# A change to a kernel

A Trainium2 kernel in raw Bass. Each change is traced through the code before it is run; then its result is given, and at the end why.

## The inputs

From the reference program:

~~~python
kernel_name = 'mk_gnn_preln_d4_gnn_r16_04ef42'
~~~

The reference program's inputs, by name, type and shape:

~~~text
x: float32 [3125, 64]
src: int32 [100000]
dst: int32 [100000]
edge_attr_64: float32 [100000, 64]
L0_gnn_Wl: float32 [64, 64]
L0_gnn_Wr: float32 [64, 64]
L0_gnn_att: float32 [1, 4, 16]
L0_gnn_W1: float32 [64, 128]
L0_gnn_b1: float32 [64]
L0_gnn_W2: float32 [64, 64]
L0_gnn_b2: float32 [64]
L1_gnn_W1: float32 [192, 64]
L1_gnn_b1: float32 [64]
L1_gnn_W2: float32 [192, 64]
L1_gnn_b2: float32 [64]
L2_gnn_W: float32 [64, 128]
L2_gnn_b: float32 [64]
L3_gnn_W_att: float32 [64, 512]
L3_gnn_att_src: float32 [8, 64]
L3_gnn_att_dst: float32 [8, 64]
L3_gnn_bias_att: float32 [64]
L3_gnn_W1: float32 [64, 128]
L3_gnn_b1: float32 [128]
L3_gnn_W2: float32 [128, 64]
L3_gnn_b2: float32 [64]
L3_gnn_ln1_g: float32 [64]
L3_gnn_ln1_b: float32 [64]
L3_gnn_ln2_g: float32 [64]
L3_gnn_ln2_b: float32 [64]
~~~

## The kernel

This version passes the check below. Parts that the changes do not touch are left out, as marked.

~~~python
import concourse.bass as bass
from concourse import mybir
from contextlib import ExitStack
import numpy as np
N, D, E = 3125, 64, 100000
P = 128
NC = -(-N // P)
NF = N // P
NR = N - NF * P
NP = NC * P
EP = 125
EC = E // EP
GT = 8
NG = E // (GT * P) + NC
NT = NG * GT
# ... lines 16 to 19 left out
REC = D + 2
EPS, SLOPE = 1e-5, 0.2
PM, DENC = 256, 448
VA = 4
BIG = 1e30
H0, H3 = 4, 8
NA = {H0: 2, H3: 4}
def build(nc, t, out):
    F, I, U, BF = mybir.dt.float32, mybir.dt.int32, mybir.dt.uint32, mybir.dt.bfloat16
    ALU, ACT, AX = mybir.AluOpType, mybir.ActivationFunctionType, mybir.AxisListType.X
    ctx = ExitStack()
    with ctx:
        def sb(name, shape, dt=F):
            return ctx.enter_context(nc.sbuf_tensor(name, shape, dt))
# ... lines 34 to 37 left out
        rec = nc.dram_tensor("rec_dram", (P * NT, REC), F).ap()
        recv = rec.rearrange("(p t) f -> p t f", p=P)
        slist = nc.dram_tensor("slist_dram", (P * NT, 2), F).ap()
        slv = slist.rearrange("(p t) f -> p t f", p=P)
# ... lines 42 to 47 stand in the diff
        triinc = sb("triinc", [P, P])
# ... lines 49 to 55 stand in the diff
        def cols(k, dt=F):
            v = arena[0:EP, k * EC:(k + 1) * EC]
            return v if dt == F else v.bitcast(dt)
# ... lines 59 to 70 left out
        V3 = sb("V3", [P, GT, H3, D])
        V3f = V3[:].rearrange("p t h d -> p (t h d)")
        at = [H3 * D]
        def under_V3(parts, *shape):
            size = int(np.prod(shape))
            at[0] += size
            names = "abc"[:len(shape)]
            return V3f[0:parts, at[0] - size:at[0]].rearrange(f"p ({' '.join(names)}) -> p {' '.join(names)}", **dict(zip(names, shape)))
        slraw = under_V3(P, NT, 2)
        blank = under_V3(P, GT, REC)
        recst = V3f[0:EP, at[0]:at[0] + 2 * GT * REC].rearrange("p (q t f) -> p q t f", q=2, t=GT)
# ... lines 82 to 84 left out
        tcol = sb("tcol", [NC, 2])
        t128 = sb("t128", [NC, 2, EP])
        endc = sb("endc", [NC, 2])
# ... lines 88 to 97 stand in the diff
        work = sb("work", [P, GT, D])
        sc = sb("sc", [P, 2, GT * H3])
        rem = sb("rem", [P, GT * H3])
        part = sb("part", [P, 2, GT, 3, H3], BF)
        sT = sb("sT", [3 * H3, 2, GT * P], BF)
        sel0 = sb("sel0", [3 * H0, H0, P], BF)
        sel3 = sb("sel3", [3 * H3, H3, P], BF)
        mx = sb("mx", [P, 2, H3])
        mn = sb("mn", [P, 2, H3])
# ... lines 107 to 113 stand in the diff
        AS = sb("AS", [P, NC, 2 * H3])
        Dn, AD = (arena2[:, k * NC * H3:(k + 1) * NC * H3] for k in range(2))
        rden, es = (arena2[:, k * NC * H3:(k + 1) * NC * H3].rearrange("p (c h) -> p c h", h=H3) for k in (2, 3))
        b1c0 = sb("b1c0", [D, 1]); b1c3 = sb("b1c3", [2 * D, 1])
        st = sb("st", [P, 4, NC])
# ... lines 119 to 131 left out
        A0 = arena2[:, 3328 + NC * D:3328 + NC * D + NC * H0 * (D // H0 + 1)]
# ... lines 133 to 141 left out
        watt = V3[0:D, 0].rearrange("p h d -> p (h d)")
# ... lines 143 to 148 left out
        acc = ps("acc", [P, 4 * 512])
        accw = ps("accw", [P, 512])
        pu = ps("pu", [P, 512])
        pt = ps("pt", [P, 1024])
        ptb = pt[:, 0:512].bitcast(BF)
# ... lines 154 to 161 stand in the diff
        S = {x: sem("s_" + x) for x in names}
        attr_v = t["edge_attr_64"].rearrange("(p j) d -> p j d", p=EP)
        block = ctx.enter_context(nc.Block())
        def turns_before(r):
# ... lines 166 to 175 left out
        def after(eng, which, val):
            if not (isinstance(val, int) and val <= 0):
                eng.wait_ge(which, val)
# ... lines 179 to 186 left out
        def pipe(eng, n, step):
            def at(i, t, all_in=False):
                step(*[Group(i, t + d) if all_in or 0 <= 4 * i + t + d < n else None for d in (1, 0, -1)])
            turns = (n - 1) // 4
            for t in range(-1, 4):
                at(0, t)
            with eng.Fori(1, turns) as i:
                for t in range(4):
                    at(i, t, True)
# ... lines 196 to 198 left out
        def _(sp):
            sp.dma_start(key_i[0], t["dst"].rearrange("(p j) -> p j", p=EP)).then_inc(S["keys"], 16)
# ... lines 201 to 204 left out
            at = 0
            for name, wd in (("L0_gnn_Wl", D), ("L0_gnn_Wr", D), ("L0_gnn_W1", 2 * D), ("L0_gnn_W2", D), ("L2_gnn_W", 2 * D)):
                sp.dma_start(wraw[:, at:at + wd], t[name]).then_inc(S["wts"], 16)
                at += wd
            for k in range(2):
# ... lines 210 to 213 left out
                sp.dma_start(attsd[:, k, :], t["L3_gnn_att_" + ("src", "dst")[k]].rearrange("h c -> (h c)").unsqueeze(0)
                             .to_broadcast([D, H3 * D])).then_inc(S["wts"], 16)
# ... lines 216 to 218 left out
            sp.dma_start(attb[:], t["L0_gnn_att"].rearrange("o h d -> o (h d)").to_broadcast([P, D])).then_inc(S["wts"], 16)
            for k, name in enumerate(("L0_gnn_b2", "L1_gnn_b1", "L1_gnn_b2", "L2_gnn_b", "L3_gnn_b2")):
                sp.dma_start(bias[:, k, :], t[name].unsqueeze(0)).then_inc(S["wts"], 16)
            for k, name in enumerate(("L3_gnn_bias_att", "L3_gnn_ln1_g", "L3_gnn_ln1_b", "L3_gnn_ln2_g", "L3_gnn_ln2_b")):
                sp.dma_start(lnb[:, k, :], t[name].unsqueeze(0).to_broadcast([P, D])).then_inc(S["wts"], 16)
            sp.dma_start(b1c0[:], t["L0_gnn_b1"].unsqueeze(1)).then_inc(S["wts"], 16)
            sp.dma_start(b1c3[:], t["L3_gnn_b1"].unsqueeze(1)).then_inc(S["wts"], 16)
            sp.wait_ge(S["blank"], 4)
            for k in range(2):
                sp.dma_start(recv[:, k * NT // 2:(k + 1) * NT // 2, :].rearrange("p (a b) f -> p a (b f)", b=GT),
                             blank[:].rearrange("p b f -> p (b f)").unsqueeze(1).to_broadcast([P, NG // 2, GT * REC])).then_inc(S["fill"], 16)
            sp.dma_start(slv, slraw[:]).then_inc(S["fill"], 16)
            def attrs(i, q, first):
                if not first:
                    sp.wait_ge(S[f"scat{q}"], i * 16 * GT)
                sp.dma_start(recst[:, q, :, 0:D], attr_v[:, bass.ds(i * 16 + q * 8, GT), :]).then_inc(S[f"attr{q}"], 16)
# ... lines 235 to 237 left out
            def recs(i, q, first):
                if not first:
                    sp.wait_ge(S["rmm"], i * 2 + q - 1)
                sp.dma_start(G[:, q, :, 0:REC], recv[:, bass.ds(i * 16 + q * 8, GT), :]).then_inc(S[f"rld{q}"], 16)
# ... lines 242 to 245 left out
            def table(k, n, src):
                sp.wait_ge(S["tsrc"], n)
                sp.dma_start(tab[k].rearrange("(c p) d -> p c d", p=P), src).then_inc(S["tb"], 16)
            def stage_gathers(x, n, R0):
                def body(a):
                    after(sp, S[f"{x}g{a.r}"], (R0[a.r] + a.turn) * 16 * GT)
                    sp.dma_start(jst[:, a.r, :], jidx[:, bass.ds(a.g * GT, GT)]).then_inc(S[f"{x}j{a.r}"], 16)
                quads(sp, n, body)
            table(0, 1, GR)
            sp.wait_ge(S["jdone"], 1)
# ... lines 256 to 266 left out
        def _(gp):
            gp.iota(iota_i[:], [[1, P]], base=0, channel_multiplier=0).then_inc(S["iota"], 1)
# ... lines 269 to 291 left out
            def hold(sem_, val, count):
                gp.wait_ge(S["pd"], count)
                gp.wait_ge(sem_, val)
                nc.gpsimd.tensor_tensor(pdum[:, 1:2], pdum[:, 0:1], pdum[:, 0:1], ALU.add).then_inc(S["pd"], 1)
# ... lines 296 to 309 left out
            def gather(x, n, R0, k, wd, freed):
                gp.wait_ge(S["tb"], 16 * (k + 1))
                def body(a):
                    hold(S[f"{x}j{a.r}"], (R0[a.r] + a.turn + 1) * 16, held[0] + a.g * 2)
                    which, val = freed(a)
                    if isinstance(val, int) and val <= 0:
                        which, val = S[f"{x}j{a.r}"], 16
                    hold(which, val, held[0] + a.g * 2 + 1)
                    for j in range(GT):
                        gp.indirect_dma_start(G[:, a.r, j, 0:wd], None, tab[k][:, :],
                                              bass.IndirectOffsetOnAxis(ap=jst[:, a.r, j:j + 1], axis=0)).then_inc(S[f"{x}g{a.r}"], 16)
# ... lines 321 to 327 left out
        def _(act):
            A = nc.scalar
            act.wait_ge(S["wtp"], 1)
            A.copy(WT[0:D, :, :], pt[0:D, 0:5 * D].rearrange("p (k d) -> p k d", d=D)).then_inc(S["wtc"], 1)
            for k in (2, 4):
                A.copy(WT[D:2 * D, k, :], pt[D:2 * D, k * D:(k + 1) * D]).then_inc(S["wtc"], 1)
            ntc, nln = [0], [0]
            def transposed(K, dst=None):
                for b in range(-(-NC // 4)):
# ... lines 337 to 339 left out
                    A.copy((T if dst is None else dst)[0:K, b * 512:b * 512 + m], pt[0:K, bank:bank + m]).then_inc(S["tc"], 1)
                    ntc[0] += 1
            def sqrt_():
                nln[0] += 1
                act.wait_ge(S["lnv"], nln[0])
                A.activation(st[:, 2, :], st[:, 1, :], ACT.Sqrt).then_inc(S["lns"], 1)
            def ff_up(n0, func, K, b1):
                for g in range(8):
                    act.wait_ge(S["up"], n0 + g + 1)
                    A.activation(T2[0:K, g * 400:(g + 1) * 400], (pu, accw)[g % 2][0:K, 0:400], func, bias=b1[:]).then_inc(S["upc"], 1)
# ... lines 350 to 352 left out
            def stage(i, q, first):
                c = bass.ds(i * 16 + q * 8, GT)
                if not first:
                    act.wait_ge(S[f"scat{q}"], i * 16 * GT)
                nc.scalar.copy(recst[:, q, :, D:D + 1], idf[1][:, c].unsqueeze(2)).then_inc(S["recst"], 1)
                nc.scalar.copy(recst[:, q, :, D + 1:D + 2], lof[0][:, c].unsqueeze(2)).then_inc(S["recst"], 1)
                nc.scalar.copy(rowst[:, q, :], rowidx[0][:, c]).then_inc(S["recst"], 1)
# ... lines 360 to 362 left out
            def stage_s(i, q, first):
                c = bass.ds(i * 16 + q * 8, GT)
                if not first:
                    act.wait_ge(S[f"sscat{q}"], i * 16 * GT)
                nc.scalar.copy(sst[:, q, :, 0:1], idf[0][:, c].unsqueeze(2)).then_inc(S["sst"], 1)
                nc.scalar.copy(sst[:, q, :, 1:2], lof[1][:, c].unsqueeze(2)).then_inc(S["sst"], 1)
                nc.scalar.copy(rowst[:, q, :], rowidx[1][:, c]).then_inc(S["sst"], 1)
# ... lines 370 to 388 stand in the diff
                        src = ptb.rearrange("p (t n) -> p t n", n=P)
# ... lines 390 to 399 stand in the diff
                        if H == H0:
# ... lines 401 to 410 stand in the diff
            ff_up(0, ACT.Gelu, D, b1c0)
            sqrt_()
            transposed(2 * D)
# ... lines 414 to 420 left out
            for c in range(NC):
# ... lines 422 to 424 left out
                A.copy(TT[c % 2], pt[:, (c % 2) * 512:(c % 2) * 512 + 512]).then_inc(S["ftc"], 1)
# ... lines 426 to 430 left out
        def _(v):
            V = nc.vector
            n = [0]
            def link(ins):
                n[0] += 1
                ins.then_inc(S["v"], 1)
                v.wait_ge(S["v"], n[0])
            v.wait_ge(S["iota"], 1)
# ... lines 439 to 444 stand in the diff
                link(V.tensor_copy(idf[l], key_i[l]))
                link(V.tensor_scalar(low_i, key_i[l], 127, None, ALU.bitwise_and))
                link(V.tensor_copy(lof[l], low_i))
# ... lines 448 to 451 left out
            with v.Fori(0, NC) as b:
                bs = iota[0:EP, bass.ds(b, 1)]
                for l in range(2):
                    V.tensor_scalar(mask[l], bkf[l], bs, 0.0, ALU.is_equal, ALU.add,
                                    accum_out=cnt[l][:, bass.ds(b, 1)]).then_inc(S["cnt"], 1)
                v.wait_ge(S["cnt"], b * 2 + 2)
            v.wait_ge(S["tot"], 1)
            link(V.tensor_scalar(tcol[:], pu[0:NC, 0:2], float(GT * P - 1), None, ALU.add))
# ... lines 460 to 462 left out
            for l in range(2):
                last = V.tensor_scalar(t128[:, l, :], ones[0:NC, 0:EP], tcol[:, l:l + 1], float(GT * P), ALU.mult, ALU.mult)
                last.then_inc(S["tcol"], 1)
            v.wait_ge(S["end"], 1)
            link(V.tensor_copy(endc[:], pu[0:NC, 8:10]))
            for l in range(2):
                link(V.tensor_copy(off[l][:], pu[0:EP, 64 + 32 * l:64 + 32 * l + NC]))
            for l in range(2):
                V.tensor_scalar(gmat[:, l, :], iota[0:NC, 0:NG], endc[:, l:l + 1], None, ALU.is_ge).then_inc(S["gm"], 1)
            v.wait_ge(S["ct"], 1)
            V.tensor_scalar(ctab[:, :], acc[0:1, 0:2 * NG], float(NC - 1), None, ALU.min).then_inc(S["ctab"], 1)
            with v.Fori(0, NC) as b:
                bs = iota[0:EP, bass.ds(b, 1)]
                for l in range(2):
                    V.tensor_scalar(mask[l], bkf[l], bs, None, ALU.is_equal).then_inc(S["vl"], 1)
                v.wait_ge(S["vl"], b * 7 + 2)
# ... lines 479 to 485 stand in the diff
            for l in range(2):
                link(V.tensor_scalar(key_i[0], slot[l], -1.0, None, ALU.add))
                link(V.tensor_scalar(key_i[1], key_i[0], 7, None, ALU.logical_shift_right))
# ... lines 489 to 491 left out
                link(V.scalar_tensor_tensor(slot[l], pos[0], float(NT), pos[1], ALU.mult, ALU.add))
                V.tensor_copy(rowidx[l][:], slot[l]).then_inc(S["rows"], 1)
            nln = [0]
            def norm(dst, src, g=None, b=None):
                link(V.tensor_reduce(st[:, 0, :], src, AX, ALU.add))
                link(V.tensor_scalar(st[:, 0, :], st[:, 0, :], 1.0 / D, None, ALU.mult))
                link(V.tensor_tensor(XC, src, st[:, 0, :].unsqueeze(2).to_broadcast([P, NC, D]), ALU.subtract))
                link(V.tensor_tensor(SQ, XC, XC, ALU.mult))
                link(V.tensor_reduce(st[:, 1, :], SQ, AX, ALU.add))
                V.tensor_scalar(st[:, 1, :], st[:, 1, :], 1.0 / D, EPS, ALU.mult, ALU.add).then_inc(S["lnv"], 1)
                nln[0] += 1
                v.wait_ge(S["lns"], nln[0])
                link(V.reciprocal(st[:, 3, :], st[:, 2, :]))
                link(V.tensor_tensor(XC, XC, st[:, 3, :].unsqueeze(2).to_broadcast([P, NC, D]), ALU.mult))
                if g is None:
                    link(V.tensor_scalar(dst, XC, 0.0, None, ALU.max))
                else:
                    link(V.tensor_tensor(XC, XC, lnb[:, g, :].unsqueeze(1).to_broadcast([P, NC, D]), ALU.mult))
                    link(V.tensor_tensor(dst, XC, lnb[:, b, :].unsqueeze(1).to_broadcast([P, NC, D]), ALU.add))
            acc_n = acc[:, 0:NC * D].rearrange("p (c d) -> p c d", d=D)
            v.wait_ge(S["wts"], 16 * 31)
            for k in range(2):
                link(V.tensor_tensor(attsd[:, k, :], attsd[:, k, :], watt, ALU.mult))
                link(V.tensor_reduce(Asd[:, k, :], attsd[:, k, :].rearrange("p (h c) -> p h c", c=D), AX, ALU.add))
# ... lines 516 to 522 stand in the diff
            V.tensor_copy(GR, acc_n).then_inc(S["tsrc"], 1)
            def rec_tiles(i, q, first):
                v.wait_ge(S[f"rld{q}"], (i + 1) * 16)
                c = bass.ds(i * 16 + q * 8, GT)
                V.tensor_copy(jidx[:, c].unsqueeze(2), G[:, q, :, D:D + 1]).then_inc(S["rcp"], 1)
                V.tensor_copy(iloc[:, c].unsqueeze(2), G[:, q, :, D + 1:REC]).then_inc(S["rcp"], 1)
                if not first:
                    v.wait_ge(S["rmm"], i * 2 + q - 1)
                V.tensor_tensor(oh[:, q], iota1.unsqueeze(1).to_broadcast([P, GT, P]),
                                G[:, q, :, D + 1:REC].to_broadcast([P, GT, P]), ALU.is_equal).then_inc(S["roh"], 1)
# ... lines 533 to 535 left out
            link(V.tensor_copy(deg[:], accw[:, 0:NC]))
            link(V.tensor_scalar(invdeg[:], deg[:], 1.0, None, ALU.max))
            link(V.reciprocal(invdeg[:], invdeg[:]))
            link(V.tensor_scalar(hasin[:], deg[:], 0.0, None, ALU.is_gt))
            deg_b = invdeg[:].unsqueeze(2).to_broadcast([P, NC, D])
            V.tensor_tensor(nbr_r[:], nbr_r[:], deg_b, ALU.mult).then_inc(S["ev"], 1)
# ... lines 542 to 552 stand in the diff
                HD = D // H0 + 1 if H == H0 else D
# ... lines 554 to 563 stand in the diff
                            after(v, S[x + "ag"], c.g - 1)
                            V.tensor_tensor(V0[:, c.q, :, :, 0:D // H0], G[:, c.r, :, 0:D].rearrange("p t (h d) -> p t h d", h=H0),
                                            w[:, c.q, 0:wd].rearrange("p (t h) -> p t h", h=H).unsqueeze(3).to_broadcast([P, GT, H0, D // H0]),
                                            ALU.mult).then_inc(S[x + "v"], 1)
                        else:
                            after(v, S[x + "ag"], c.g)
                            for k in range(GT - VA):
                                V.tensor_tensor(V3[:, k], G[:, c.r, k, 0:D].unsqueeze(1).to_broadcast([P, H, D]),
# ... lines 572 to 596 stand in the diff
                        s_a = sc[:, a.q, 0:wd]
                        after(v, S[x + "u"], nu * a.g)
                        if H == H0:
                            V.tensor_tensor(work[:], pu[:, :].rearrange("p (t d) -> p t d", d=D), G[:, a.r, :, 0:D], ALU.add).then_inc(S[x + "u"], 1)
                            v.wait_ge(S[x + "u"], nu * a.g + 1)
                            V.scalar_tensor_tensor(work[:], work[:], SLOPE, work[:], ALU.mult, ALU.max).then_inc(S[x + "u"], 1)
                            v.wait_ge(S[x + "u"], nu * a.g + 2)
                            V.tensor_tensor(work[:], work[:], attb[:].unsqueeze(1).to_broadcast([P, GT, D]), ALU.mult).then_inc(S[x + "u"], 1)
                            v.wait_ge(S[x + "u"], nu * a.g + 3)
                            after(v, S[x + "d"], 2 * (a.g - 1))
                            V.tensor_reduce(s_a, work[:].rearrange("p t (h d) -> p (t h) d", h=H0), AX, ALU.add).then_inc(S[x + "u"], 1)
                        else:
                            after(v, S[x + "d"], 2 * (a.g - 1))
                            V.tensor_tensor(s_a.rearrange("p (t h) -> p t h", h=H), pu[:, 0:wd].rearrange("p (t h) -> p t h", h=H),
                                            G[:, a.r, :, D:D + H], ALU.add).then_inc(S[x + "u"], 1)
                            v.wait_ge(S[x + "u"], nu * a.g + 1)
                            V.scalar_tensor_tensor(s_a, s_a, SLOPE, s_a, ALU.mult, ALU.max).then_inc(S[x + "u"], 1)
                        v.wait_ge(S[x + "u"], nu * (a.g + 1))
                        after(v, S[x + "st"], a.g - 1)
# ... lines 616 to 621 left out
                        V.tensor_tensor(r3, s3, p3[0], ALU.subtract).then_inc(S[x + "sp"], 1)
                        v.wait_ge(S[x + "sp"], 5 * a.g + 2)
                        V.tensor_copy(p3[1], r3).then_inc(S[x + "sp"], 1)
                        v.wait_ge(S[x + "sp"], 5 * a.g + 3)
# ... lines 626 to 631 stand in the diff
                        w_b = w[:, b.q, 0:wd]
                        pm = (accw if H == H0 else pu)[:, PM:PM + wd]
# ... lines 634 to 656 stand in the diff
            A0v = A0[:].rearrange("p (c h e) -> p c h e", c=NC, h=H0)
            den = es[:, :, 0:H0]
            link(V.tensor_scalar(den, A0v[:, :, :, D // H0], 1e-16, None, ALU.add))
            link(V.reciprocal(den, den))
            for c in range(NC):
                last = V.tensor_tensor(CAT[:, c, 0:D].rearrange("p (h d) -> p h d", h=H0), A0v[:, c, :, 0:D // H0],
                                       es[:, c, 0:H0].unsqueeze(2).to_broadcast([P, H0, D // H0]), ALU.mult)
            last.then_inc(S["v"], 1)
            n[0] += 1
            V.tensor_copy(CAT[:, :, D:2 * D], Hn[:]).then_inc(S["ev"], 1)
# ... lines 667 to 684 stand in the diff
                    continue
                if r == 1:
                    link(V.tensor_scalar(XC, acc_n, 0.0, None, ALU.max))
                else:
                    link(V.tensor_tensor(XC, acc_n, hasin[:].unsqueeze(2).to_broadcast([P, NC, D]), ALU.mult))
# ... lines 690 to 697 stand in the diff
            V.tensor_copy(TB3[:, :, D:D + H3], AS[:, :, 0:H3]).then_inc(S["tsrc"], 1)
            Mv = M[:].rearrange("p (c h) -> p c h", h=H3)
            link(V.tensor_copy(AD[:].rearrange("p (c h) -> p c h", h=H3), AS[:, :, H3:2 * H3]))
            link(V.tensor_tensor(Mv, AS[:, :, 0:H3], AS[:, :, H3:2 * H3], ALU.add))
            link(V.scalar_tensor_tensor(Mv, Mv, SLOPE, Mv, ALU.mult, ALU.max))
            link(V.memset(Dn[:], 1.0))
# ... lines 704 to 706 left out
            last.then_inc(S["init3"], 1)
            v.wait_ge(S["init3"], 1)
            attention("d", NG, H3)
            Dv = Dn[:].rearrange("p (c h) -> p c h", h=H3)
            link(V.tensor_scalar(rden[:], Dv, 1e-16, None, ALU.add))
            link(V.reciprocal(rden[:], rden[:]))
            link(V.tensor_scalar(rden[:], rden[:], 1.0 / H3, None, ALU.mult))
            for c in range(NC):
                o = acc3[:, c * H3 * D:(c + 1) * H3 * D].rearrange("p (h d) -> p h d", d=D)
                V.tensor_tensor(o, o, rden[:, c, :].unsqueeze(2).to_broadcast([P, H3, D]), ALU.mult).then_inc(S["fac"], 1)
            v.wait_ge(S["fmm"], NC)
# ... lines 718 to 724 stand in the diff
            V.tensor_tensor(OUTN, X[:], Hn[:], ALU.add).then_inc(S["xp"], 1)
        @block.tensor
        def _(pe):
            pe.wait_ge(S["cnt"], 2 * NC)
            pe.wait_ge(S["const"], 5)
            for l in range(2):
                last = nc.tensor.matmul(pu[0:NC, l:l + 1], cnt[l][:], ones[0:EP, 0:1], start=True, stop=True)
            last.then_inc(S["tot"], 1)
            pe.wait_ge(S["tcol"], 2)
            nc.tensor.matmul(pu[0:NC, 8:10], triinc[0:NC, 0:NC], tcol[:], start=True, stop=True)
            for l in range(2):
                o = pu[0:EP, 64 + 32 * l:64 + 32 * l + NC]
# ... lines 737 to 740 left out
            last = nc.tensor.matmul(acc[0:1, 0:2 * NG], ones[0:NC, 0:1], gmat[:, :, :].rearrange("p l t -> p (l t)"), start=True, stop=True)
            last.then_inc(S["ct"], 1)
            pe.wait_ge(S["wts"], 16 * 31)
            at = 0
            for k, wd in enumerate((D, D, 2 * D, D, 2 * D)):
                last = nc.tensor.transpose(pt[0:wd, k * D:(k + 1) * D], wraw[:, at:at + wd], ident[0:D, 0:D])
                at += wd
# ... lines 748 to 776 left out
            def zero_acc():
                for k in range(4):
                    nc.tensor.matmul(acc[:, k * 512:(k + 1) * 512], zrow[0:1, 0:P], zrow[0:1, :], start=True, stop=True,
                                     skip_group_check=True)
                zero_accw()
            def zero_accw():
                nc.tensor.matmul(accw[:, :], zrow[0:1, 0:P], zrow[0:1, :], start=True, stop=True, skip_group_check=True)
            pe.wait_ge(S["ctab"], 1)
            pe.wait_ge(S["ev"], 1)
            transposes(Hn[:], D)
            product([(T, D, WT[0:D, 0, :])], D)
            pe.wait_ge(S["ev"], 2)
            product([(T, D, WT[0:D, 1, :])], D)
            pe.wait_ge(S["tsrc"], 1)
            def chunk_of(g):
                return nc.values_load(ctab[0:1, bass.ds(g, 1)], engines=[mybir.EngineType.PE], min_val=0, max_val=NC - 1)
            zero_acc()
            def rec_mm(i, q, first):
                chunk = chunk_of(i * 2 + q)
                pe.wait_ge(S["roh"], 2 * i + q + 1)
                o, od = acc[:, bass.ds(chunk * D, D)], accw[:, bass.ds(chunk, 1)]
                for k in range(GT):
                    nc.tensor.matmul(o, oh[:, q, k, :], G[:, q, k, 0:D], start=False, stop=True, skip_group_check=True)
                    last = nc.tensor.matmul(od, oh[:, q, k, :], ones[:, 0:1], start=False, stop=True, skip_group_check=True)
                last.then_inc(S["rmm"], 1)
            pairs(pe, PAIRS, rec_mm)
            def attention(x, n, H, table, width):
                sel = sel0 if H == H0 else sel3
                HD = D // H0 + 1 if H == H0 else D
                pmb = accw if H == H0 else pu
                def step(a, b, c):
                    def spread(h):
                        after(pe, S[x + "mx"], H * b.g + h - 1)
                        for j in range(2):
# ... lines 811 to 859 stand in the diff
                        if a and H == H3:
                            pe.wait_ge(S[x + "u"], 2 * a.g + 1)
                        for k in range(GT):
                            last = nc.tensor.matmul(pmb[:, PM + k * H:PM + (k + 1) * H], ohT[:, b.q, k, :], mn[:, b.q, 0:H],
                                                    start=True, stop=True)
                        last.then_inc(S[x + "pm"], 1)
                    if a:
                        pe.wait_ge(S[x + "sp"], 5 * (a.g + 1))
                        after(pe, S[x + "sc"], a.g)
                        pa = part[:, a.q].rearrange("p t k h -> p (t k h)")
                        for k in range(GT):
                            last = nc.tensor.transpose(psT[0:3 * H, k * P:(k + 1) * P], pa[:, k * 3 * H:(k + 1) * 3 * H], identb[:])
                        last.then_inc(S[x + "st"], 1)
                pipe(pe, n, step)
            pe.wait_ge(S["ev"], 3)
            pe.wait_ge(S["jdone"], 1)
            pe.wait_ge(S["sel"], 8)
            GLf = area(0)
            attention("a", NG0, H0, GLf, D)
            pe.wait_ge(S["ev"], 4)
# ... lines 880 to 882 left out
            for r in range(3):
                pe.wait_ge(S["tsrc"], 2 + r)
                zero_acc()
                def mean_mm(a):
                    chunk = chunk_of(a.g)
                    pe.wait_ge(S["coh"], r * NG + a.g + 1)
                    pe.wait_ge(S[f"cg{a.r}"], (turns_before(r)[a.r] + a.turn + 1) * 16 * GT)
                    o = acc[:, bass.ds(chunk * D, D)]
                    for k in range(GT):
                        last = nc.tensor.matmul(o, oh[:, a.r, k, :], G[:, a.r, k, 0:D], start=False, stop=True, skip_group_check=True)
                    last.then_inc(S["cmm"], 1)
                quads(pe, NG, mean_mm)
                pe.wait_ge(S["ev"], 5 + r)
# ... lines 896 to 902 left out
            pe.wait_ge(S["ev"], 8)
            transposes(Hn[:], D)
            product([(T, D, Asd[:].rearrange("p s h -> p (s h)"))], 2 * H3)
            pe.wait_ge(S["tsrc"], 5)
            pe.wait_ge(S["init3"], 1)
# ... lines 908 to 923 left out
            pe.wait_ge(S["ev"], 9)
# ... lines 925 to 946 left out
~~~

## The check

Each version is built for the chip and then run in the instruction-level simulator with its race detector on. The run must end, and the outputs must be finite and agree with the reference within bounds. A version can fail by a data race, a semaphore race, a deadlock, NaN or inf, wrong values, a read of memory that it has not written, or a refusal by the build. The simulator fills memory that was never written with NaN and refuses most reads of bytes that still belong to an earlier tile.

## Change 1, to the kernel above

~~~diff
--- before.py
+++ after.py
@@ -42,6 +42,7 @@
         tab = [nc.dram_tensor(f"tab{k}_dram", (NP, w), F).ap() for k, w in enumerate((D, D, D, D, D + H3))]
         iota = sb("iota", [P, P])
         iota1 = iota[:, :]
+        iotab = sb("iotab", [P, P], BF)
         ones = sb("ones", [P, P])
         zrow = sb("zrow", [1, 512])
         tri = sb("tri", [P, P])
@@ -49,7 +50,7 @@
         ident = sb("ident", [P, P])
         identb = sb("identb", [P, P], BF)
         jidx = sb("jidx", [P, 2 * NT], U)
-        iloc = sb("iloc", [P, 2 * NT])
+        iloc = sb("iloc", [P, 2 * NT], BF)
         ctab = sb("ctab", [1, 2 * NG], I)
         arena = sb("arena", [P, 13312])
         arena2 = sb("arena2", [P, 6628])
@@ -88,10 +89,10 @@
         sst = sb("sst", [EP, 2, GT, 2])
         rowst = sb("rowst", [EP, 2, GT], U)
         pdum = sb("pdum", [P, 2])
-        vdum = sb("vdum", [1, 1])
+        vdum = sb("vdum", [1, 4])
         G = sb("G", [P, 4, GT, D + H3])
         oh = sb("oh", [P, 4, GT, P])
-        ohb = sb("ohb", [P, GT, P], BF)
+        ohb = sb("ohb", [P, 2, GT, P], BF)
         ohT = sb("ohT", [P, 2, GT, P])
         pen = sb("pen", [P, 2, GT, P], BF)
         jst = sb("jst", [P, 4, GT], U)
@@ -107,7 +108,7 @@
         cr = sb("cr", [P, 2, H3])
         w = sb("w", [P, 2, GT * H3])
         V0 = sb("V0", [P, 2, GT, H0, D // H0 + 1])
-        junk = sb("junk", [P, GT * P], BF)
+        junk = sb("junk", [P, 2, GT * P], BF)
         X = sb("X", [P, NC, D])
         Hn = sb("Hn", [P, NC, D])
         M = sb("M", [P, NC * H3])
@@ -154,8 +155,8 @@
         psT = pt[:, 512:1024].bitcast(BF)
         names = """iota sel rcp jdone const keys v cnt tot tcol end gm ct ctab rows blank fill attr0 attr1 recst pd scat0 scat1 sst
             sscat0 sscat1 rld0 rld1 roh rmm vl slist nbr x wts wtp wtc lnv lns tsrc tp tc lin ev tb up upc xp
-            aoh aohb atr aoht apen aown au asp ast asc abc amx amn acr apm ad aw av aag aA
-            doh dohb dtr doht dpen down du dsp dst dsc dbc dmx dmn dcr dpm dd dw dv dva dag dA
+            aoh aohf atr aoht apen aown au asp ast asc abc amx amn acr apm ad aw av aag aA
+            doh dohf dtr doht dpen down du dsp dst dsc dbc dmx dmn dcr dpm dd dw dv dva dag dA
             coh cmm init3
             es fac ftp ftc fmm out""".split()
         names += [f"{x}{k}{r}" for x in "acd" for k in "jg" for r in range(4)]
@@ -370,19 +371,20 @@
             pairs(act, SG, stage_s)
             A = nc.scalar
             def attention(x, n, H):
+                def rescale(b):
+                    act.wait_ge(S[x + "mn"], 3 * b.g + 2)
+                    after(act, S[x + "A"], NA[H] * (b.g - 1))
+                    A.activation(cr[:, b.q, 0:H], cr[:, b.q, 0:H], ACT.Exp).then_inc(S[x + "cr"], 1)
                 def step(a, b, c):
-                    if a:
-                        act.wait_ge(S[x + "oh"], a.g + 1)
-                        after(act, S[x + "tr"], a.g)
-                        A.copy(ohb[:], oh[:, a.r]).then_inc(S[x + "ohb"], 1)
+                    def weighted(k):
+                        for h in range(H):
+                            last = A.activation(V3[:, k, h, :], G[:, c.r, k, 0:D], ACT.Copy,
+                                                scale=w[:, c.q, k * H + h:k * H + h + 1])
+                        last.then_inc(S[x + "va"], 1)
                     if c and H == H3:
                         act.wait_ge(S[x + "w"], c.g + 1)
                         after(act, S[x + "ag"], c.g)
-                        for k in range(GT - VA, GT):
-                            for h in range(H):
-                                last = A.activation(V3[:, k, h, :], G[:, c.r, k, 0:D], ACT.Copy,
-                                                    scale=w[:, c.q, k * H + h:k * H + h + 1])
-                            last.then_inc(S[x + "va"], 1)
+                        weighted(GT - VA)
                     if a:
                         act.wait_ge(S[x + "tr"], a.g + 1)
                         after(act, S[x + "pm"], a.g - 1)
@@ -390,10 +392,22 @@
                         A.copy(ohT[:, a.q], src).then_inc(S[x + "oht"], 1)
                         after(act, S[x + "mx"], (a.g - 1) * H)
                         A.activation(pen[:, a.q], src, ACT.Copy, bias=-BIG, scale=BIG).then_inc(S[x + "pen"], 1)
+                    if c and H == H3:
+                        for k in range(GT - VA + 1, GT):
+                            weighted(k)
+                    if a:
+                        act.wait_ge(S[x + "oh"], a.g + 1)
+                        after(act, S[x + "ag"], a.g - 3)
+                        A.copy(oh[:, a.r], ohb[:, a.q]).then_inc(S[x + "ohf"], 1)
+                    if b and H == H0:
+                        rescale(b)
+                    if a:
+                        act.wait_ge(S[x + "st"], a.g + 1)
+                        after(act, S[x + "bc"], H * (a.g - 1))
+                        A.copy(sT[0:3 * H, a.q], psT[0:3 * H]).then_inc(S[x + "sc"], 1)
                     if b:
-                        act.wait_ge(S[x + "mn"], 3 * b.g + 2)
-                        after(act, S[x + "A"], NA[H] * (b.g - 1))
-                        A.activation(cr[:, b.q, 0:H], cr[:, b.q, 0:H], ACT.Exp).then_inc(S[x + "cr"], 1)
+                        if H == H3:
+                            rescale(b)
                         act.wait_ge(S[x + "d"], 2 * b.g + 2)
                         after(act, S[x + "ag"], b.g - 1)
                         A.activation(w[:, b.q, 0:GT * H], w[:, b.q, 0:GT * H], ACT.Exp).then_inc(S[x + "w"], 1)
@@ -401,10 +415,6 @@
                             act.wait_ge(S[x + "w"], 2 * b.g + 1)
                             A.copy(V0[:, b.q, :, :, D // H0:], w[:, b.q, 0:GT * H].rearrange("p (t h o) -> p t h o", h=H, o=1)
                                    ).then_inc(S[x + "w"], 1)
-                    if a:
-                        act.wait_ge(S[x + "st"], a.g + 1)
-                        after(act, S[x + "bc"], H * (a.g - 1))
-                        A.copy(sT[0:3 * H, a.q], psT[0:3 * H]).then_inc(S[x + "sc"], 1)
                 pipe(act, n, step)
             attention("a", NG0, H0)
             transposed(2 * D)
@@ -439,6 +449,7 @@
             link(V.tensor_copy(iota[:], iota_i[:]))
             v.wait_ge(S["const"], 5)
             link(V.tensor_copy(identb[:], ident[:]))
+            link(V.tensor_copy(iotab[:], iota[:]))
             link(V.memset(sone, 1.0))
             v.wait_ge(S["keys"], 32)
             for l in range(2):
@@ -479,7 +490,7 @@
                 for l in range(2):
                     V.tensor_tensor_scan(pos[l], sone, mask[l], off[l][:, bass.ds(b, 1)], ALU.mult, ALU.add).then_inc(S["vl"], 1)
                 v.wait_ge(S["vl"], b * 7 + 4)
-                V.memset(vdum[:], 0.0).then_inc(S["vl"], 1)
+                V.memset(vdum[:, 0:1], 0.0).then_inc(S["vl"], 1)
                 for l in range(2):
                     V.copy_predicated(slot[l], mask[l].bitcast(U), pos[l]).then_inc(S["vl"], 1)
                 v.wait_ge(S["vl"], b * 7 + 7)
@@ -516,7 +527,7 @@
             link(V.memset(M[:], -BIG))
             norm(Hn[:], X[:])
             link(V.memset(A0[:], 0.0))
-            V.memset(vdum[:], 0.0).then_inc(S["ev"], 1)
+            V.memset(vdum[:, 0:1], 0.0).then_inc(S["ev"], 1)
             v.wait_ge(S["lin"], 1)
             V.tensor_copy(GL, acc_n).then_inc(S["ev"], 1)
             v.wait_ge(S["lin"], 2)
@@ -542,11 +553,11 @@
             v.wait_ge(S["slist"], 16)
             link(V.tensor_copy(iloc[:, NT:2 * NT], slraw[:, :, 1]))
             link(V.tensor_copy(jidx[:, NT:2 * NT], slraw[:, :, 0]))
-            V.memset(vdum[:], 0.0).then_inc(S["jdone"], 1)
+            V.memset(vdum[:, 0:1], 0.0).then_inc(S["jdone"], 1)
             def chunk_of(g):
                 return nc.values_load(ctab[0:1, bass.ds(g, 1)], engines=[mybir.EngineType.DVE], min_val=0, max_val=NC - 1)
-            def onehots(which, a):
-                V.tensor_tensor(oh[:, a.r], iota1.unsqueeze(1).to_broadcast([P, GT, P]),
+            def onehots(o, which, a):
+                V.tensor_tensor(o, iotab[:].unsqueeze(1).to_broadcast([P, GT, P]),
                                 iloc[:, bass.ds(a.g * GT, GT)].unsqueeze(2).to_broadcast([P, GT, P]),
                                 ALU.is_equal).then_inc(which, 1)
             def attention(x, n, H):
@@ -554,10 +565,51 @@
                 wd = GT * H
                 nu = 4 if H == H0 else 2
                 Asum = A0 if H == H0 else acc3
+                def new_maximum(b):
+                    m = M[:, bass.ds(chunk_of(b.g) * H, H)]
+                    v.wait_ge(S[x + "mx"], H * (b.g + 1))
+                    after(v, S[x + "pm"], b.g - 1)
+                    V.tensor_tensor(mn[:, b.q, 0:H], m, mx[:, b.q, 0:H], ALU.max).then_inc(S[x + "mn"], 1)
+                    v.wait_ge(S[x + "mn"], 3 * b.g + 1)
+                    after(v, S[x + "A"], NA[H] * (b.g - 1))
+                    V.tensor_tensor(cr[:, b.q, 0:H], m, mn[:, b.q, 0:H], ALU.subtract).then_inc(S[x + "mn"], 1)
+                    v.wait_ge(S[x + "mn"], 3 * b.g + 2)
+                    V.tensor_tensor(m, mn[:, b.q, 0:H], mn[:, b.q, 0:H], ALU.max).then_inc(S[x + "mn"], 1)
                 def step(a, b, c):
+                    def maxima(heads):
+                        for h in heads:
+                            v.wait_ge(S[x + "bc"], H * b.g + h + 1)
+                            after(v, S[x + "mx"], H * b.g + h - 1)
+                            V.memset(vdum[:, 1 + h % 2:2 + h % 2], 0.0)
+                            V.tensor_tensor_reduce(out=junk[:, h % 2], in0=pen[:, b.q].rearrange("p t n -> p (t n)"),
+                                                   in1=acc[:, (h % 2) * 1024:(h % 2) * 1024 + 1024], scale=1.0, scalar=-BIG,
+                                                   op0=ALU.add, op1=ALU.max, accum_out=mx[:, b.q, h:h + 1]).then_inc(S[x + "mx"], 1)
+                    def add_up():
+                        cc = chunk_of(c.g)
+                        v.wait_ge(S[x + "ag"], c.g + 1)
+                        v.wait_ge(S[x + "cr"], c.g + 1)
+                        at = NA[H] * c.g
+                        after(v, S[x + "A"], at)
+                        so = Asum[:, bass.ds(cc * (H * HD), H * HD)]
+                        V.tensor_tensor(so.rearrange("p (h d) -> p h d", h=H), so.rearrange("p (h d) -> p h d", h=H),
+                                        cr[:, c.q, 0:H].unsqueeze(2).to_broadcast([P, H, HD]), ALU.mult).then_inc(S[x + "A"], 1)
+                        if H == H3:
+                            dn = Dn[:, bass.ds(cc * H, H)]
+                            V.tensor_tensor(dn, dn, cr[:, c.q, 0:H], ALU.mult).then_inc(S[x + "A"], 1)
+                        v.wait_ge(S[x + "A"], at + 1)
+                        V.tensor_tensor(so, so, accw[:, 0:H * HD], ALU.add).then_inc(S[x + "A"], 1)
+                        if H == H3:
+                            v.wait_ge(S[x + "A"], at + 2)
+                            V.tensor_tensor(dn, dn, pu[:, DENC:DENC + H], ALU.add).then_inc(S[x + "A"], 1)
                     if a:
-                        after(v, S[x + "ag"], a.g - 3)
-                        onehots(S[x + "oh"], a)
+                        after(v, S[x + "tr"], a.g - 1)
+                        after(v, S[x + "ohf"], a.g - 1)
+                        onehots(ohb[:, a.q], S[x + "oh"], a)
+                    if b:
+                        v.wait_ge(S[x + "pen"], b.g + 1)
+                        after(v, S[x + "mn"], 3 * (b.g - 1))
+                    if b and H == H0:
+                        maxima(range(2))
                     if c:
                         v.wait_ge(S[x + "w"], (2 if H == H0 else 1) * (c.g + 1))
                         if H == H0:
@@ -572,25 +624,9 @@
                                                 w[:, c.q, k * H:(k + 1) * H].unsqueeze(2).to_broadcast([P, H, D]),
                                                 ALU.mult).then_inc(S[x + "v"], 1)
                     if b:
-                        v.wait_ge(S[x + "pen"], b.g + 1)
-                        after(v, S[x + "mn"], 3 * (b.g - 1))
-                        for h in range(H):
-                            v.wait_ge(S[x + "bc"], H * b.g + h + 1)
-                            after(v, S[x + "mx"], H * b.g + h)
-                            V.memset(vdum[:], 0.0)
-                            V.tensor_tensor_reduce(out=junk[:], in0=pen[:, b.q].rearrange("p t n -> p (t n)"),
-                                                   in1=acc[:, (h % 2) * 1024:(h % 2) * 1024 + 1024], scale=1.0, scalar=-BIG,
-                                                   op0=ALU.add, op1=ALU.max, accum_out=mx[:, b.q, h:h + 1]).then_inc(S[x + "mx"], 1)
-                        cb = chunk_of(b.g)
-                        m = M[:, bass.ds(cb * H, H)]
-                        v.wait_ge(S[x + "mx"], H * (b.g + 1))
-                        after(v, S[x + "pm"], b.g - 1)
-                        V.tensor_tensor(mn[:, b.q, 0:H], m, mx[:, b.q, 0:H], ALU.max).then_inc(S[x + "mn"], 1)
-                        v.wait_ge(S[x + "mn"], 3 * b.g + 1)
-                        after(v, S[x + "A"], NA[H] * (b.g - 1))
-                        V.tensor_tensor(cr[:, b.q, 0:H], m, mn[:, b.q, 0:H], ALU.subtract).then_inc(S[x + "mn"], 1)
-                        v.wait_ge(S[x + "mn"], 3 * b.g + 2)
-                        V.tensor_tensor(m, mn[:, b.q, 0:H], mn[:, b.q, 0:H], ALU.max).then_inc(S[x + "mn"], 1)
+                        maxima(range(2, 4) if H == H0 else range(4))
+                    if b and H == H0:
+                        new_maximum(b)
                     if a:
                         v.wait_ge(S[f"{x}g{a.r}"], (a.turn + 1) * 16 * GT)
                         v.wait_ge(S[x + "own"], a.g + 1)
@@ -626,6 +662,11 @@
                         V.tensor_tensor(r3, r3, p3[1], ALU.subtract).then_inc(S[x + "sp"], 1)
                         v.wait_ge(S[x + "sp"], 5 * a.g + 4)
                         V.tensor_copy(p3[2], r3).then_inc(S[x + "sp"], 1)
+                    if b and H == H3:
+                        maxima(range(4, H))
+                        new_maximum(b)
+                    if c and H == H3:
+                        add_up()
                     if b:
                         v.wait_ge(S[x + "pm"], b.g + 1)
                         after(v, S[x + "ag"], b.g - 1)
@@ -634,23 +675,8 @@
                         V.tensor_tensor(w_b, sc[:, b.q, 0:wd], pm, ALU.subtract).then_inc(S[x + "d"], 1)
                         v.wait_ge(S[x + "d"], 2 * b.g + 1)
                         V.tensor_scalar(w_b, w_b, 0.0, None, ALU.min).then_inc(S[x + "d"], 1)
-                    if c:
-                        cc = chunk_of(c.g)
-                        v.wait_ge(S[x + "ag"], c.g + 1)
-                        v.wait_ge(S[x + "cr"], c.g + 1)
-                        at = NA[H] * c.g
-                        after(v, S[x + "A"], at)
-                        so = Asum[:, bass.ds(cc * (H * HD), H * HD)]
-                        V.tensor_tensor(so.rearrange("p (h d) -> p h d", h=H), so.rearrange("p (h d) -> p h d", h=H),
-                                        cr[:, c.q, 0:H].unsqueeze(2).to_broadcast([P, H, HD]), ALU.mult).then_inc(S[x + "A"], 1)
-                        if H == H3:
-                            dn = Dn[:, bass.ds(cc * H, H)]
-                            V.tensor_tensor(dn, dn, cr[:, c.q, 0:H], ALU.mult).then_inc(S[x + "A"], 1)
-                        v.wait_ge(S[x + "A"], at + 1)
-                        V.tensor_tensor(so, so, accw[:, 0:H * HD], ALU.add).then_inc(S[x + "A"], 1)
-                        if H == H3:
-                            v.wait_ge(S[x + "A"], at + 2)
-                            V.tensor_tensor(dn, dn, pu[:, DENC:DENC + H], ALU.add).then_inc(S[x + "A"], 1)
+                    if c and H == H0:
+                        add_up()
                 pipe(v, n, step)
                 v.wait_ge(S[x + "A"], NA[H] * n)
             attention("a", NG0, H0)
@@ -667,18 +693,18 @@
             v.wait_ge(S["lin"], 3)
             link(V.tensor_tensor(X[:], X[:], acc_n, ALU.add))
             norm(Hn[:], X[:])
-            V.memset(vdum[:], 0.0).then_inc(S["tsrc"], 1)
+            V.memset(vdum[:, 0:1], 0.0).then_inc(S["tsrc"], 1)
             for r in range(3):
                 def gathered(a):
                     after(v, S["cmm"], r * NG + a.g - 3)
-                    onehots(S["coh"], a)
+                    onehots(oh[:, a.r], S["coh"], a)
                 quads(v, NG, gathered)
                 v.wait_ge(S["cmm"], (r + 1) * NG)
                 link(V.tensor_copy(CAT[:, :, 0:D], Hn[:]))
                 link(V.tensor_tensor(CAT[:, :, D:2 * D], acc_n, deg_b, ALU.mult))
                 if r == 2:
                     link(V.tensor_tensor(CAT[:, :, D:2 * D], CAT[:, :, D:2 * D], Hn[:], ALU.subtract))
-                V.memset(vdum[:], 0.0).then_inc(S["ev"], 1)
+                V.memset(vdum[:, 0:1], 0.0).then_inc(S["ev"], 1)
                 v.wait_ge(S["lin"], 4 + r)
                 if r == 0:
                     V.tensor_scalar(Hn[:], acc_n, 0.0, None, ALU.max).then_inc(S["tsrc"], 1)
@@ -690,8 +716,8 @@
                 link(V.tensor_tensor(X[:], X[:], XC, ALU.add))
                 norm(Hn[:], X[:])
                 if r == 1:
-                    V.memset(vdum[:], 0.0).then_inc(S["tsrc"], 1)
-            V.memset(vdum[:], 0.0).then_inc(S["ev"], 1)
+                    V.memset(vdum[:, 0:1], 0.0).then_inc(S["tsrc"], 1)
+            V.memset(vdum[:, 0:1], 0.0).then_inc(S["ev"], 1)
             v.wait_ge(S["lin"], 7)
             link(V.tensor_copy(AS[:], acc[:, 0:NC * 2 * H3].rearrange("p (c h) -> p c h", h=2 * H3)))
             link(V.tensor_copy(TB3[:, :, 0:D], Hn[:]))
@@ -718,7 +744,7 @@
             link(V.tensor_tensor(Hn[:], Hn[:], acc_n, ALU.add))
             link(V.tensor_tensor(Hn[:], Hn[:], lnb[:, 0, :].unsqueeze(1).to_broadcast([P, NC, D]), ALU.add))
             norm(Hn[:], Hn[:], 1, 2)
-            V.memset(vdum[:], 0.0).then_inc(S["ev"], 1)
+            V.memset(vdum[:, 0:1], 0.0).then_inc(S["ev"], 1)
             v.wait_ge(S["lin"], 8)
             link(V.tensor_tensor(Hn[:], Hn[:], acc_n, ALU.add))
             norm(Hn[:], Hn[:], 3, 4)
@@ -811,49 +837,58 @@
                             last = nc.tensor.matmul(acc[:, (h % 2) * 1024 + j * 512:(h % 2) * 1024 + j * 512 + 512], sel[:, h, :],
                                                     sT[0:3 * H, b.q, j * 512:(j + 1) * 512], start=True, stop=True)
                         last.then_inc(S[x + "bc"], 1)
-                    if b:
-                        pe.wait_ge(S[x + "sc"], b.g + 1)
-                        spread(0)
-                        spread(1)
-                    if a:
-                        pe.wait_ge(S[x + "ohb"], a.g + 1)
-                        after(pe, S[x + "pen"], a.g)
-                        after(pe, S[x + "oht"], a.g)
-                        for k in range(GT):
-                            last = nc.tensor.transpose(ptb[:, k * P:(k + 1) * P], ohb[:, k, :], identb[:])
-                        last.then_inc(S[x + "tr"], 1)
-                    if b:
-                        spread(2)
-                    if c:
-                        after(pe, S[x + "A"], NA[H] * c.g)
-                        if H == H0:
-                            pe.wait_ge(S[x + "v"], c.g + 1)
-                            for k in range(GT):
-                                last = nc.tensor.matmul(accw[:, 0:H * HD], oh[:, c.r, k, :], V0[:, c.q, k].rearrange("p h e -> p (h e)"),
-                                                        start=k == 0, stop=k == GT - 1)
-                        else:
-                            pe.wait_ge(S[x + "w"], c.g + 1)
-                            for k in range(GT):
-                                nc.tensor.matmul(pu[:, DENC:DENC + H], oh[:, c.r, k, :], w[:, c.q, k * H:(k + 1) * H],
-                                                 start=k == 0, stop=k == GT - 1)
-                            for k in range(GT):
-                                if k < GT - VA:
-                                    pe.wait_ge(S[x + "v"], (GT - VA) * c.g + k + 1)
-                                else:
-                                    pe.wait_ge(S[x + "va"], VA * c.g + k - (GT - VA) + 1)
-                                last = nc.tensor.matmul(accw[:, 0:H * HD], oh[:, c.r, k, :], V3[:, k].rearrange("p h d -> p (h d)"),
-                                                        start=k == 0, stop=k == GT - 1)
-                        last.then_inc(S[x + "ag"], 1)
-                    if b:
-                        for h in range(3, H):
-                            spread(h)
-                    if a:
+                    def own_rows():
                         rows = table[:, bass.ds(chunk_of(a.g) * width, width)]
                         pe.wait_ge(S[x + "oht"], a.g + 1)
                         after(pe, S[x + "u"], (4 if H == H0 else 2) * (a.g - 1) + 1)
                         for k in range(GT):
                             last = nc.tensor.matmul(pu[:, k * width:(k + 1) * width], ohT[:, a.q, k, :], rows, start=True, stop=True)
                         last.then_inc(S[x + "own"], 1)
+                    def gathered(k):
+                        if H == H0:
+                            left = V0[:, c.q, k].rearrange("p h e -> p (h e)")
+                        else:
+                            left = V3[:, k].rearrange("p h d -> p (h d)")
+                            if k < GT - VA:
+                                pe.wait_ge(S[x + "v"], (GT - VA) * c.g + k + 1)
+                            else:
+                                pe.wait_ge(S[x + "va"], VA * c.g + k - (GT - VA) + 1)
+                        m = nc.tensor.matmul(accw[:, 0:H * HD], oh[:, c.r, k, :], left, start=k == 0, stop=k == GT - 1)
+                        if k == GT - 1:
+                            m.then_inc(S[x + "ag"], 1)
+                    if b:
+                        pe.wait_ge(S[x + "sc"], b.g + 1)
+                        spread(0)
+                        spread(1)
+                    if a:
+                        pe.wait_ge(S[x + "oh"], a.g + 1)
+                        after(pe, S[x + "pen"], a.g)
+                        after(pe, S[x + "oht"], a.g)
+                        for k in range(GT):
+                            last = nc.tensor.transpose(ptb[:, k * P:(k + 1) * P], ohb[:, a.q, k, :], identb[:])
+                        last.then_inc(S[x + "tr"], 1)
+                    if b and H == H0:
+                        spread(2)
+                    if c:
+                        after(pe, S[x + "A"], NA[H] * c.g)
+                        pe.wait_ge(S[x + "ohf"], c.g + 1)
+                        if H == H0:
+                            pe.wait_ge(S[x + "v"], c.g + 1)
+                        else:
+                            pe.wait_ge(S[x + "w"], c.g + 1)
+                            for k in range(GT):
+                                nc.tensor.matmul(pu[:, DENC:DENC + H], oh[:, c.r, k, :], w[:, c.q, k * H:(k + 1) * H],
+                                                 start=k == 0, stop=k == GT - 1)
+                    for k in range(GT):
+                        if c:
+                            gathered(k)
+                        if b and H == H3 and k + 2 < H:
+                            spread(k + 2)
+                        if k == 3:
+                            if b and H == H0:
+                                spread(3)
+                            if a:
+                                own_rows()
                     if b:
                         pe.wait_ge(S[x + "mn"], 3 * b.g + 1)
                         after(pe, S[x + "d"], 2 * b.g - 1)
~~~

### Trace

1. Hunks in order.
- Adds `iotab` (BF16). `iloc` becomes BF16. `vdum` becomes [1,4]. `ohb` and `junk` get two slots.
- Semaphore `ohb` is replaced by `ohf`.
- ACT: `rescale` and `weighted` are split out. The copy now runs from `ohb[:, a.q]` to `oh[:, a.r]`, and the `sT` copy moves earlier.
- DVE set-up: `iotab` is filled, and the memsets are narrowed to `vdum[:, 0:1]`.
- DVE attention: `onehots` takes its output. `new_maximum`, `maxima` and `add_up` become functions placed differently for H0 and H3.
- Mean rounds: `onehots(oh[:, a.r], S["coh"], a)`.
- PE: `own_rows` and `gathered` are split out. Spreads and own rows are interleaved with the aggregation into `accw`.

2. Space and dtypes. NG = 97 + 25 = 122, NT = 976. `iloc` falls from 7808 to 3904 bytes, `ohb` and `junk` gain 2048 each, `iotab` 256, `vdum` 12: net +460 bytes, and the full total cannot be formed. Are the compares still exact? Local positions come from `bitwise_and 127`, and integers 0..127 are exact in bf16. The blank marker's line is left out. `iotab` is written under `link` before any attention. The transposed `ohb` is bf16 into `ptb`, also bf16. Closed.

3. `ohb` and `oh`. With s the turn, a = s+1, b = s, c = s-1. DVE writes `ohb[:, a.q]` after `tr` ≥ a-1 and `ohf` ≥ a-1. For a=2 that is 1 and 1, so group 0 has been transposed and copied. For a=5, both are 4, covering group 3, the slot's previous user. ACT writes `oh[:, a.r]` after `after(act, S[x + "ag"], a.g - 3)`: a=4 needs 1, so group 0 has been gathered. PE reads it after `pe.wait_ge(S[x + "ohf"], c.g + 1)`. The last group's `ag` is waited by DVE in `add_up` before the mean rounds rewrite `oh`. Closed.

4. `vdum` and `junk`. TTR h waits `mx` ≥ H*b+h-1, so may it collide with TTR h-1 still running? They use `junk[:, h % 2]` and `vdum[:, 1 + h % 2:...]`. The previous user of the slot is h-2, or H-2 of the group before for h=0, and that count covers it. `mx` is written one column per head, and its earlier reader is closed by `after(v, S[x + "mn"], 3 * (b.g - 1))`.

5. Deadlock in H0. DVE: ohb(a), TTR 0,1, V0(c), TTR 2,3, maximum(b), scores(a), pm wait, `add_up`. PE: spread 0,1, transposes, spread 2 (needs TTR 0), `gathered` 0..3, spread 3 (needs TTR 1), own rows, `gathered` 4..7, pm. TTR 3 needs spread 3, which needs V0, issued before it on DVE. ACT makes `oht` before `rescale`, so own rows are not held by the maximum. ACT's `sT` waits for `st`, which needs `sp` from the scores. No cycle.

6. Deadlock in H3. PE at k issues `gathered(k)` and `spread(k + 2)`. At k=3, spread 5 needs `mx` ≥ 8b+4, so TTR 0..3, which DVE issues before waiting `own`. Then own rows go out. `gathered(4)` needs `va`, from `weighted(4)`, the first thing ACT does. Spread 6 needs TTR 4, issued after the scores, which by then have their `own`. `weighted(5..7)` sit before ACT's `st` wait. `add_up` needs `ag` c+1, after spread 7, which needs TTR 5, issued earlier. No cycle.

7. Does interleaving break the open group in `accw`? Between k=0 and k=7 PE writes only `acc` (spreads) and `pu` (own rows). The zero region is per bank by the Trainium skill's PSUM page, so the `accw` bits survive. In H3 the `DENC` group in `pu` ends with `stop` before own rows start. Clearing bits leaves its data. Closed.

8. Bank of `pu` in H3, taken writer by writer. `acc` fills four banks, `accw` one, `pu` one, `pt` two. `pu` holds own rows at 0:64, pm at 256:320 and the denominator at 448:456, all in one bank.
- `DENC` (c) against DVE: the previous denominator read is closed by `after(pe, S[x + "A"], NA[H] * c.g)`, the pm read by `w` c+1, which follows `d`, and the score read of b by the previous turn's `u` wait.
- Own rows (a) against the denominator read of c: DVE waits `ag` c+1, signalled at k=7, after own rows at k=3. Closed.
- pm (b) against the score read of a: `pe.wait_ge(S[x + "u"], 2 * a.g + 1)` orders it. The columns are disjoint, so that wait serves the bank.

9. pm (b) against the denominator read of c remains. Before the change DVE did `v.wait_ge(S[x + "pm"], b.g + 1)` first, then `V.tensor_tensor(dn, dn, pu[:, DENC:DENC + H], ALU.add)`. Now H3 runs `new_maximum(b)`, then `add_up()`, and only then waits `pm`. For b=1, c=0: the first `mn` increment of `new_maximum` makes `mn` = 4, which releases PE's `pe.wait_ge(S[x + "mn"], 3 * b.g + 1)`. `d` ≥ 1 holds from group 0, and `u` ≥ 5 holds since the scores of a=2 come earlier. PE then writes `pu[:, 256:320]`.

10. Does anything order the read at `pu[:, 448:456]` after that write? `add_up` waits for `ag` ≥ 1, `cr` ≥ 1 and its own `A` counts. `ag` precedes pm on PE, and `cr` 1 comes from ACT's previous turn. None follows pm(1). Does PE wait for the read? Its waits before pm are `mn`, `d` and `u`; the `A` wait for group 0 comes a turn later, at `DENC` of c=1. So PE writes and DVE reads one bank on the same 128 partitions with no order in either direction.

11. Weight of step 10. The Trainium skill's PSUM page says TensorE write and VectorE read on one bank × quadrant collide even with disjoint columns, and asks for semaphore guarding by bank. In time, DVE has several operations, two of 512 elements, between the `mn` increment and the denominator read, while PE has eight 8-column matmuls; an actual overlap is unlikely, but that is a delay, not an order. H0 keeps `add_up` after the pm wait, where pm shares `accw` with the sum.

12. Remaining places. `cr[:, b.q]` is rewritten after `A` ≥ NA*(b-1), so group b-2 is done. `V3` is rewritten after `ag` ≥ c on both engines. `sT[:, a.q]` is rewritten after `bc` ≥ H*(a-1). All close.

13. Forecast. Values, slots and progress hold. The one fault is in attention "d": the pm matmuls and the denominator read share the `pu` bank unordered in every turn with both b and c. An order-based detector that works by bank reports it; one that looks only at bytes or actual overlap in time would pass the kernel. A data race is the likelier result.

Verdict before the run: it fails with a data race (chance of passing: 36 in 100).

### Result

The version failed with a data race.

~~~text
PsumBankConflict: PSUM bank conflict (core 0): DVE READ(pu) and the earlier PE WRITE(pu) both use PSUM bank 5, partitions 0-31, and nothing orders them: the earlier instruction is PE instruction #17261 and engine DVE is only synchronized with PE instructions through #17253.
Prior Instruction I-10229 :  PE Matmult out=[dt.float32@pu_set+312:[[512, 128], [1, 8]]] in=[dt.float32@mn_set+8:[[16, 128], [1, 8]], dt.float32@ohT_set+1920:[[2048, 128], [1, 128]]] start_tensor_calc=True stop_tensor_calc=True tile_size=(128, 128) tile_position=(0, 0)  update:S[s_dpm]++1
Current Instruction I-5889 : DVE TensorTensor wait:S[s_dA]>=2 out=[dt.float32@arena2_set:R[DVE_tmp_5884][[6628, 128], [1, 8]]] in=[dt.float32@arena2_set:R[DVE_tmp_5884][[6628, 128], [1, 8]], dt.float32@pu_set+448:[[512, 128], [1, 8]]] op=AluOpType.add  update:S[s_dA]++1
~~~

## Trying a fix

Steps 9 and 10 found this. PE #17261 writes `pu_set+312`, pm tile k = 7 of group 1. DVE I-5889 reads `pu_set+448`, group 0's denominator, waiting `S[s_dA]>=2`. DVE knows PE only through #17253, eight matmuls earlier. The repair orders the read after pm.

~~~diff
--- before.py
+++ after.py
@@ -601,4 +601,6 @@
                         if H == H3:
                             v.wait_ge(S[x + "A"], at + 2)
+                            if b:
+                                v.wait_ge(S[x + "pm"], b.g + 1)
                             V.tensor_tensor(dn, dn, pu[:, DENC:DENC + H], ALU.add).then_inc(S[x + "A"], 1)
                     if a:
~~~

DVE now reads the denominator only after the eight pm matmuls. PE's next write to `pu`, the next `DENC` group, already waits for `A`. No cycle arises: pm needs `mn` from `new_maximum(b)` and `u` from the scores, both issued before `add_up`, and older `d`. No space or count changes; with no `b` the wait is absent. A second fault hidden behind the first stop is the main risk. Chance of passing: 86 in 100.

The patched version passed the check.

The run confirms that ordering the denominator read after pm satisfies the check, and that no second fault stopped it there; the patched version was not run on a chip. The patch cures the fault. It gives up the overlap of that final add with the pm matmuls, while the moved `add_up()` otherwise stays. In turns with both `b` and `c`, attention "d" now meets the later `pm` wait already satisfied.

## Why change 1 failed

The rule comes from the Trainium skill's PSUM page: guard by bank × quadrant, disjoint columns included. Before the change the `pm` wait stood ahead of `add_up`'s work and put the denominator read after the pm matmuls, while PE's `A` wait guarded the next `DENC` write. On a chip simultaneous access raises `PSUM_COLLISION`; whether these two would overlap is not run.

The trace in hindsight. The forecast was right, and steps 9 and 10 decided it. The result settles step 11's doubt: the checker judges by order and bank, and it met the PE write as the earlier one. Step 2's blank marker rests on a left-out line, and step 8's own-row extent on a left-out width argument. No second fault was named, and the patched version showed none in the check; it leaves H0's sum after the `pm` wait.

To carry over. When a PSUM read is moved ahead of a semaphore wait, list every other engine's access to that bank and quadrant, reads and disjoint columns included, and check that a remaining wait orders each one before or after the moved read.
